# A change to a kernel

A Trainium2 kernel in raw Bass. Each change is traced through the code before it is run; then its result is given, and at the end why.

## The inputs

From the reference program:

~~~python
kernel_name = 'mk_flamingo_gated_d1_seqx_r8_40e133'
~~~

The reference program's inputs, by name, type and shape:

~~~text
x: float32 [32, 128, 128]
ctx_1024: float32 [32, 128, 128]
g_xattn: float32 [1]
g_ffn: float32 [1]
L0_xattn_Wq_w: float32 [128, 128]
L0_xattn_Wq_b: float32 [128]
L0_xattn_Wk_w: float32 [128, 128]
L0_xattn_Wk_b: float32 [128]
L0_xattn_Wv_w: float32 [128, 128]
L0_xattn_Wv_b: float32 [128]
L0_xattn_Wo_w: float32 [128, 128]
L0_xattn_Wo_b: float32 [128]
L0_ffn_norm_scale: float32 [128]
L0_ffn_w_router: float32 [8, 128]
L0_ffn_w_up: float32 [8, 704, 128]
L0_ffn_w_down: float32 [8, 128, 352]
~~~

## The kernel

This version passes the check below. Parts that the changes do not touch are left out, as marked.

~~~python
import concourse.bass as bass
import numpy as np
from concourse import mybir
from contextlib import ExitStack
F32 = mybir.dt.float32
BF16 = mybir.dt.bfloat16
U32 = mybir.dt.uint32
I32 = mybir.dt.int32
ALU = mybir.AluOpType
ACT = mybir.ActivationFunctionType
AX = mybir.AxisListType
B, S, D = 32, 128, 128
NH, DK = 16, 8
NI = NH // 2
E, H = 8, 352
CH = 4
NCH = B // CH
# ... lines 18 to 25 left out
HC = -(-H // 128)
EW = 2 * H + HC * D
CAP = B * S + 128
TRASH = E * CAP
TILE_BITS = (TRASH // 128).bit_length()
SLOTS = 128 * 2 ** TILE_BITS
R = 8
NT = -(-(2 * B * S + E * 127) // 128)
NT += -NT % R
RW = 132
NCA = 3 * 128
WARM1, WARM2, WARM3, WARM4 = 24, 2, 16, 4
# ... lines 38 to 43 stand in the diff
PAD_ROW = B * S
SCORE_SCALE = float(1.0 / np.sqrt(np.float32(DK)))
def counts(value):
    return not isinstance(value, int) or value > 0
def apart(eng, sem):
    eng.sem_inc(sem, 1)
class Chain:
    def __init__(self, eng, sem, base):
        self.eng, self.sem, self.base, self.n = eng, sem, base, 0
    def link(self, ins):
        self.n += 1
        ins.then_inc(self.sem, 1)
        self.eng.wait_ge(self.sem, self.base + self.n)
def flamingo(nc, x, ctx_in, gates, consts, wqk, bqk, wv, bvb, wo, bob, nscale, wr, wup, wdn, tokrow, out):
    ctx = ExitStack()
    with ctx:
        def sb(name, shape, dt=F32):
            return ctx.enter_context(nc.sbuf_tensor(name, shape, dt))
        def sem(name):
            return ctx.enter_context(nc.semaphore(name))
        slots_dram = nc.dram_tensor("slots_dram", [SLOTS, RW], F32, kind="Internal").ap()
        con = sb("con", [128, 5 * 128 + 64 + 2 + 2 * NT])
        ident, cosT, sinT = con[:, 0:128], con[:, 128:256], con[:, 256:384]
# ... lines 67 to 81 left out
        ns_sb = sb("ns_sb", [128, 1])
        wr_sb = sb("wr_sb", [128, E])
        tok_sb = sb("tok_sb", [128, B, 2], U32)
        tg, silu_table = sb("tg", [128, 2]), sb("silu_table", [128, 1])
        mhalf = sb("mhalf", [128, 2, CH])
        x_sb = sb("x_sb", [128, B, D])
        ctx_sb = sb("ctx_sb", [128, 2, CH, D])
        xh = sb("xh", [128, CH, D])
# ... lines 90 to 101 left out
        on, onT = sb("on", [128, D]), sb("onT", [128, D])
# ... lines 103 to 107 left out
        fscale, fbias = sb("fscale", [128, B]), sb("fbias", [128, B])
# ... lines 109 to 121 left out
        wf_sb = sb("wf_sb", [128, E * EW])
# ... lines 123 to 135 left out
        word = sb("word", [1, NT // 4], I32)
# ... lines 137 to 140 left out
        xs = sb("xs", [128, R, RW])
        xT = sb("xT", [128, 2, 128])
        sg, hh = sb("sg", [128, 2, H]), sb("hh", [128, 2, H])
        hT = sb("hT", [128, 2, HC * 128])
        ys = sb("ys", [128, R, D])
        yi, yc = sb("yi", [128, R], U32), sb("yc", [128, R])
        bank = [ctx.enter_context(nc.psum_tensor(f"bank{i}", [128, 512], F32)) for i in range(8)]
        SB, STB, PVB, SMALL, HB, PR = bank[0:2], bank[2:4], bank[4], bank[5], bank[6], bank[7]
        Y, TB = PR, HB
        heads_ps = HB[:, :].rearrange("p (h d) -> p h d", h=NH)
        mT_ps = SB[1][0:NH, 0:S]
# ... lines 152 to 163 left out
        a_tg, a_xh, a_xT, a_exp, a_aT, a_xn, a_nT, a_e = map(
            sem, ("a_tg", "a_xh", "a_xT", "a_exp", "a_aT", "a_xn", "a_nT", "a_e"))
        d_max, d_mT, d_rc, d_on, d_x1, d_q = map(sem, ("d_max", "d_mT", "d_rc", "d_on", "d_x1", "d_q"))
# ... lines 167 to 169 left out
        a_oT, pe_heads, d_bn, d_sc, d_tp, d_fs, d_ntg = map(
            sem, ("a_oT", "pe_heads", "d_bn", "d_sc", "d_tp", "d_fs", "d_ntg"))
# ... lines 172 to 175 left out
        wf_in, padded, based = sem("wf_in"), sem("padded"), [sem(f"based{i}") for i in range(2)]
        pe_cnt, pe_ts, pe_tab, d_nt, d_ts, d_tab, d_tc = map(
            sem, ("pe_cnt", "pe_ts", "pe_tab", "d_nt", "d_ts", "d_tab", "d_tc"))
        tile_in = [sem(f"tile_in{r}") for r in range(R)]
        sent = [sem(f"sent{r}") for r in range(R)]
        f_x, f_up, f_hT, f_y = map(sem, ("f_x", "f_up", "f_hT", "f_y"))
        fa_x, fa_g, fa_y, fd_i, fd_h, fd_hT = map(sem, ("fa_x", "fa_g", "fa_y", "fd_i", "fd_h", "fd_hT"))
        def tile_after(q, r, k):
            return q + (r + k) // R, (r + k) % R
        def is_tile(q, r):
            return not isinstance(q, int) or R * q + r < NT
        def there(n):
            return 0 <= n < NCH
        def real(b):
            return 0 <= b < B
        block = ctx.enter_context(nc.Block())
        @block.sync
        def _(sp):
# ... lines 194 to 224 left out
            def maxima(b):
                sp.wait_ge(d_mT, b + 1)
# ... lines 227 to 241 left out
            for dst, src in ((bv3[:, :], bvb), (bo_sb[:, :], bob), (wo_sb[:, :], wo), (ns_sb[:, :], nscale),
# ... lines 243 to 257 left out
            wf = wf_sb[:, :].rearrange("p (e w) -> p e w", e=E)
            def ffn_weights(u):
                sp.dma_start(wf[:, u, 0:2 * H], wup[:, u * 2 * H:(u + 1) * 2 * H]).then_inc(wf_in, 16)
                n = u - (E - HC)
                if n >= 0:
                    rows_n = min(128, H - 128 * n)
                    sp.dma_start(wf[0:rows_n, :, 2 * H + n * D:2 * H + (n + 1) * D],
                                 wdn[128 * n:128 * n + rows_n, :].rearrange("p (e w) -> p e w", e=E)).then_inc(wf_in, 16)
            for b in range(B):
# ... lines 267 to 284 left out
            def pads():
                sp.wait_ge(d_nt, 2)
                for e in range(E):
                    row = sp.value_load(padrow[0:1, e:e + 1], min_val=0, max_val=TRASH - 128)
                    sp.dma_start(slots_dram[bass.ds(row, 128), :], pad_sb[:, :]).then_inc(padded, 16)
            def body(q):
                for r in range(R):
                    t = R * q + r
                    if r % 2 == 0:
                        pair = sp.value_load(rows2[0:1, bass.ds(R // 2 * q + r // 2, 1)], min_val=0, max_val=4 ** TILE_BITS - 1)
                    row = ((pair >> (TILE_BITS * (r % 2))) & (2 ** TILE_BITS - 1)) * 128
                    if counts(t - R + 1):
                        sp.wait_ge(f_x, t - R + 1)
                    if counts(t - R + 1):
                        sp.wait_ge(fd_i, t - R + 1)
                    apart(sp, s_apart)
                    sp.dma_start(xs[:, r, :], slots_dram[bass.ds(row, 128), :]).then_inc(tile_in[r], 16)
                    if isinstance(q, int):
# ... lines 303 to 308 left out
            sp.wait_ge(d_tab, 1)
            sp.wait_ge(scattered[0], 16 + 128 * ((NA + 1) // 2))
            sp.wait_ge(scattered[1], 16 + 128 * (NA // 2))
            for q in range(QA):
                body(q)
            sp.wait_ge(d_tab, 2)
# ... lines 315 to 322 left out
        def _(pool):
# ... lines 324 to 351 left out
            def scatter(c, k, kk):
                if k == 0 and kk == 0:
                    slots_ready(c)
                nc.gpsimd.indirect_dma_start(
                    out=slots_dram, out_offset=bass.IndirectOffsetOnAxis(ap=slu[:, c % 2, k, kk:kk + 1], axis=0),
                    in_=xr[:, c % 2, k, kk, :], in_offset=None).then_inc(scattered[c % 2], 16)
            def scatter_between(b, c, k):
                for kk in range(2):
                    pool.wait_ge(a_exp, 4 * b + 2 + 2 * kk)
# ... lines 361 to 371 left out
            nc.gpsimd.memset(pad_sb[:, D:D + 1].bitcast(U32), PAD_ROW).then_inc(zeroed, 1)
# ... lines 373 to 385 left out
            for b in range(B):
# ... lines 387 to 413 left out
            def send(q):
                for r in range(R):
                    t = R * q + r
                    if isinstance(q, int):
                        if 14 <= t < 14 + CH:
                            scatter_both(NCH - 1, t - 14)
                    if counts(t):
                        meets = pool.value_load(order[0:1, bass.ds(t, 1)], min_val=0, max_val=16)
                        pool.wait_ge(sent[(r - 1) % R], meets + 16 * (q + (r - 1) // R + 1))
                    if r >= 2 or counts(q):
                        pool.wait_ge(sent[(r - 2) % R], meets + 16 * (q + (r - 2) // R + 1))
                    if r >= 3 or counts(q):
                        pool.wait_ge(sent[(r - 3) % R], 16 * (q + (r - 3) // R + 2))
                    pool.wait_ge(fa_y, t + 1)
                    apart(pool, p_apart)
                    nc.gpsimd.indirect_dma_start(
                        out=out.rearrange("b s d -> (b s) d"), out_offset=bass.IndirectOffsetOnAxis(ap=yi[:, r:r + 1], axis=0),
# ... lines 431 to 435 left out
            pool.wait_ge(d_tab, 1)
# ... lines 437 to 439 left out
            pool.wait_ge(d_tab, 2)
# ... lines 441 to 443 left out
        def _(act):
            def normalise(n):
# ... lines 446 to 448 left out
                for k in range(CH):
                    last = nc.scalar.activation(xh[:, k, :], x_sb[:, CH * n + k, :], ACT.Identity,
                                                bias=nmr[:, k:k + 1], scale=rs[:, k:k + 1])
                last.then_inc(a_xh, 1)
            def transposed_x(n, ps):
# ... lines 454 to 456 left out
                nc.scalar.activation(xTs[:, :], ps[:, :], ACT.Copy).then_inc(a_xT, 1)
            def transposed_ctx(n, ps):
# ... lines 459 to 462 left out
                nc.scalar.activation(cTs[:, :], ps[:, :], ACT.Copy).then_inc(a_cT, 1)
            def high(n, t, ps):
# ... lines 465 to 467 left out
                nc.scalar.activation(parts[:, t, 0, :], ps[:, :], ACT.Identity, bias=bqk_sb[:, t:t + 1])\
# ... lines 469 to 472 left out
            def values(n, ps):
# ... lines 474 to 476 left out
                nc.scalar.activation(v9[:, n % 2, :, :, 0:DK], ps[:, :].rearrange("p (k h d) -> p k h d", k=CH, h=NH),
                                     ACT.Copy).then_inc(a_v, 1)
            def exponent(b, g):
# ... lines 480 to 482 left out
                nc.scalar.activation(pt[:, 4 * g:4 * g + 4, :], STB[g % 2][:, :].rearrange("p (h s) -> p h s", h=4),
                                     ACT.Exp, scale=SCORE_SCALE).then_inc(a_exp, 1)
            def heads_out(b):
                act.wait_ge(pe_pv, 4 * b + 4)
                if b:
                    act.wait_ge(pe_heads, b)
                nc.scalar.activation(oT[:, :, :].rearrange("p g s -> p (g s)"), PVB[:, :], ACT.Copy).then_inc(a_oT, 1)
            def attended(b):
                act.wait_ge(pe_aT, b + 1)
                if b:
                    act.wait_ge(pe_o, b)
                nc.scalar.activation(onT[:, :], SMALL[:, 0:D], ACT.Copy).then_inc(a_aT, 1)
            def rows(c, batches):
                act.wait_ge(d_sc2, c + 1)
                act.wait_ge(scattered[c % 2], 16 + 128 * (c // 2))
                for k in batches:
                    last = nc.scalar.activation(xr[:, c % 2, k, :, 0:D], x_sb[:, CH * c + k:CH * c + k + 1, :].to_broadcast([128, 2, D]),
                                                ACT.Identity, bias=nb2[:, k:k + 1], scale=rs2[:, c % 2, 1, k:k + 1])
                if CH - 1 in batches:
                    last.then_inc(a_xn, 1)
            def base(c):
                act.wait_ge(d_fs, c + 1)
                for b in range(CH * c, CH * (c + 1)):
                    last = nc.scalar.activation(x_sb[:, b, :], x_sb[:, b, :], ACT.Identity,
                                                bias=fbias[:, b:b + 1], scale=fscale[:, b:b + 1])
                last.then_inc(a_base, 1)
            def rows_transposed(c):
                act.wait_ge(pe_nT, c + 1)
                if c:
                    act.wait_ge(pe_r, c)
                nc.scalar.activation(nTs[:, :], (PR, HB)[c // (NCH - 1)][:, :], ACT.Identity, scale=ns_sb[:, 0:1]).then_inc(a_nT, 1)
            def expert_exp(c):
                act.wait_ge(d_top, c + 1)
                nc.scalar.activation(ee[:, :, :], sub[:, :, :], ACT.Exp).then_inc(a_e, 1)
# ... lines 517 to 522 stand in the diff
            act.dma_start(gate_sb[:, :], gates).then_inc(g_in, 16)
            normalise(0)
            act.wait_ge(g_in, 16)
            nc.scalar.activation(tg[:, :], gate_sb[:, :], ACT.Tanh).then_inc(a_tg, 1)
            transposed_x(0, HB)
            transposed_ctx(0, PR)
            act.wait_ge(c_in, 16 * NW0)
            normalise(1)
            high(0, 0, STB[0])
            act.wait_ge(w2_in, 16 * NW2)
            values(0, SMALL)
# ... lines 534 to 536 left out
            transposed_ctx(1, PR)
            middle(0, 1)
            act.wait_ge(zeroed, 2)
            act.wait_ge(a_mk, 1)
            stack_k_rest((1, 4))
            act.wait_ge(p_lk, 1)
            stack_k_rest((2,))
            high(1, 0, HB)
            high(1, 1, PR)
            middle(1, 0)
            for b in range(B):
                c, u = b // CH, b % CH
                if real(b - 1):
                    heads_out(b - 1)
# ... lines 551 to 556 stand in the diff
                if u == 1 and there(c + 2):
                    transposed_x(c + 2, PR)
                if u == 2 and there(c + 2):
                    high(c + 2, 0, PR)
                if u == 3 and there(c + 2):
                    high(c + 2, 1, PR)
                if u == 2 and there(c - 1) and c < NCH - 1:
                    rows(c - 1, (2, 3))
                if u == 2 and c == NCH - 1:
                    rows_transposed(c - 1)
                if real(b):
                    exponent(b, 2)
                if real(b - 1):
                    attended(b - 1)
# ... lines 571 to 575 left out
                    normalise(c + 2)
                if u == 1 and there(c + 2):
                    transposed_ctx(c + 2, PR)
                if u == 1 and there(c - 1):
                    rows(c - 1, (0, 1))
                if u == 1 and c == NCH - 1:
                    rows(c - 1, (2, 3))
                if u == 2 and there(c - 1) and c < NCH - 1:
                    rows_transposed(c - 1)
                if u == 3 and c == NCH - 1:
# ... lines 586 to 600 stand in the diff
                if counts(t - 1):
                    act.wait_ge(fd_h, t - 1)
                nc.scalar.activation(sg[:, r % 2, :], bank[2 * (r % 2)][:, 0:H], ACT.Silu).then_inc(fa_g, 1)
            def result(q, r):
                t = R * q + r
                act.wait_ge(f_y, t + 1)
                if counts(q):
                    act.wait_ge(sent[r], 16 * (q + 1))
# ... lines 609 to 614 stand in the diff
                    rows(NCH - 1, (2, 3))
                if t == 5:
                    rows_transposed(NCH - 1)
                if t == 7:
# ... lines 619 to 632 stand in the diff
                        routing(R * q + r)
                    if is_tile(*tile_after(q, r, 3)):
                        rows_up(*tile_after(q, r, 3))
                    if is_tile(*tile_after(q, r, 2)):
                        gate(*tile_after(q, r, 2))
                    result(q, r)
            for q in range(QA):
                body(q)
            with act.Fori(QA, NT // R - 1) as q:
                body(q)
            body(NT // R - 1)
        @block.vector
        def _(dve):
            bias = Chain(dve, d_bo, 0)
            def bias_high():
                dve.wait_ge(pe_bo, 1)
                bias.link(nc.vector.tensor_tensor(bop[:, 0, :], SB[1][0:3, 0:D], bo_sb[:, :], ALU.add))
# ... lines 650 to 654 left out
            def bias_rows():
                bias.link(nc.vector.tensor_scalar(bop[:, 0, :], bhigh[:, 0, :], ident[0:3, 0:1], None, ALU.mult))
                bias.link(nc.vector.scalar_tensor_tensor(bop[:, 1, :], bhigh[:, 1, :], ident[0:3, 1:2], bop[:, 0, :],
                                                         ALU.mult, ALU.add))
                nc.vector.scalar_tensor_tensor(bop3[:, :], bhigh[:, 2, :], ident[0:3, 2:3], bop[:, 1, :], ALU.mult, ALU.add)\
# ... lines 660 to 699 left out
            def remainder(n, t, ps):
# ... lines 701 to 703 left out
                nc.vector.scalar_tensor_tensor(r1[:, t, :], ps[:, :], bqk_sb[:, t:t + 1], parts[:, t, 0, :],
                                               ALU.add, ALU.subtract).then_inc((d_rq, d_rk)[t], 1)
            def maximum(b, g):
# ... lines 707 to 710 left out
                nc.vector.tensor_reduce(nmx[:, b % 2, at:at + 4], SB[g % 2][:, :].rearrange("p (h s) -> p h s", h=4),
                                        AX.X, ALU.max, negate=True).then_inc(d_max, 1)
# ... lines 713 to 717 left out
            def maximum_low(b):
                dve.wait_ge(d_mh, b + 1)
                nc.vector.tensor_tensor(mTs[:, b % 2, 1, :], mT_ps, mTs[:, b % 2, 0, :], ALU.subtract).then_inc(d_mT, 1)
# ... lines 721 to 723 left out
            def divide(b):
                if b:
                    dve.wait_ge(pe_aT, b)
                dve.wait_ge(d_rc, b + 1)
                nc.vector.tensor_tensor(on[:, :].rearrange("p (h d) -> p h d", h=NH), heads_ps[:, :, 0:DK],
                                        rc[:, :].unsqueeze(2).to_broadcast([128, NH, DK]), ALU.mult).then_inc(d_on, 1)
            def add_attention(b):
                dve.wait_ge(pe_o, b + 1)
                dve.wait_ge(a_xh, b // CH + 1)
                nc.vector.scalar_tensor_tensor(x_sb[:, b, :], SMALL[:, D:2 * D], tg[:, 0:1], x_sb[:, b, :],
# ... lines 734 to 784 left out
            def place_rows(c):
# ... lines 786 to 790 left out
                nc.vector.tensor_copy(xr[:, c % 2, :, :, D:D + 1].bitcast(U32), tok_sb[:, CH * c:CH * c + CH, :].unsqueeze(3))
# ... lines 792 to 798 left out
            def probabilities(c, step):
# ... lines 800 to 805 left out
                if step == 2:
                    dve.wait_ge(d_pr, 2 * c + 2)
                    nc.vector.scalar_tensor_tensor(xr[:, c % 2, :, :, D + 1], ee[:, :, 0:2], tg[:, 1:2],
# ... lines 809 to 811 left out
            def tiles_counted(p):
                dve.wait_ge(pe_cnt, p + 1)
                n = (NA, NCH)[p]
# ... lines 815 to 836 left out
            def tiles_taken(p):
                n = TILES[p]
                m = (NA, NCH)[p]
# ... lines 840 to 852 left out
            def tiles_listed(p):
                n, t = TILES[p], TILE0[p]
                lo, hi = (0, TA // 4 - 1) if p == 0 else (TA // 4 - 1, NT // 4)
                dve.wait_ge(pe_tab, p + 1)
# ... lines 857 to 863 left out
                first, low = TB[0:1, TABLE + 2 * n:TABLE + 3 * n], TB[0:1, TABLE + 3 * n:TABLE + 4 * n]
                high = TB[0:1, TABLE + 4 * n:TABLE + 5 * n]
                nc.vector.tensor_scalar(firsts[:, 2 + t:2 + t + n], first, 16.0, None, ALU.mult)
# ... lines 867 to 875 left out
                nc.vector.scalar_tensor_tensor(word[:, lo:hi], w3[:, lo:hi], float(8 ** 4), w4[:, lo:hi], ALU.mult, ALU.add)\
                    .then_inc(d_tab, 1)
# ... lines 878 to 883 left out
            nc.vector.memset(xr[:, :, :, :, D + 2:RW], 0.0).then_inc(d_zero, 1)
# ... lines 885 to 908 left out
            nc.vector.tensor_copy(identb, ident)
# ... lines 910 to 927 left out
            remainder(1, 1, PR)
            shift(2)
            dve.wait_ge(scattered[1], 16)
            for b in range(B):
# ... lines 932 to 950 left out
                if real(b - 1):
                    divide(b - 1)
                if u == 2 and there(c + 2):
                    remainder(c + 2, 0, PR)
                if u == 3 and there(c + 2):
                    remainder(c + 2, 1, PR)
# ... lines 957 to 975 left out
                    statistics(c + 3)
                if u == 3 and there(c + 3):
                    variance(c + 3)
                if real(b + 2):
                    maximum_high(b + 2)
                    maximum_low(b + 2)
                if u == 1 and there(c + 2):
                    rotate_q(c + 2)
                if u == 0 and there(c - 2):
                    take_positions(c - 2)
# ... lines 986 to 1000 stand in the diff
                if u == 3 and there(c + 3):
                    widen(c + 3)
                if real(b - 1):
# ... lines 1004 to 1010 stand in the diff
                dve.wait_ge(tile_in[r], 16 * (q + 1))
                if counts(q):
                    dve.wait_ge(sent[r], 16 * (q + 1))
                nc.vector.tensor_copy(yi[:, r:r + 1], xs[:, r, D:D + 1].bitcast(U32))
                nc.vector.tensor_copy(yc[:, r:r + 1], xs[:, r, D + 1:D + 2]).then_inc(fd_i, 1)
            def hidden(q, r):
                t = R * q + r
                dve.wait_ge(fa_g, t + 1)
                dve.wait_ge(f_up, 2 * t + 2)
                if counts(t - 1):
                    dve.wait_ge(f_hT, t - 1)
                nc.vector.tensor_tensor(hh[:, r % 2, :], sg[:, r % 2, :], bank[2 * (r % 2) + 1][:, 0:H], ALU.mult)\
                    .then_inc(fd_h, 1)
            def hidden_down(q, r):
                t = R * q + r
                dve.wait_ge(f_hT, t + 1)
# ... lines 1027 to 1034 stand in the diff
                if t == 1:
                    scales2(c)
                if t == 7:
                    take_scores(c)
                    choose_values(c)
                if t == 8:
                    choose_experts(c)
                if t == 9:
                    choose_masks(c)
                    choose_sum(c)
                if t == 11:
                    take_positions(c)
                    probabilities(c, 0)
                    place_rows(c)
                if t == 12:
                    probabilities(c, 1)
                    place(c)
                if t == 13:
                    probabilities(c, 2)
                    place_numbers(c)
                if t == 15:
                    tiles_counted(1)
                if t == 17:
                    tiles_spread(1)
                if t == 18:
                    tiles_taken(1)
                if t == 20:
# ... lines 1062 to 1081 stand in the diff
                        routing(R * q + r)
                    if is_tile(*tile_after(q, r, 2)):
                        hidden(*tile_after(q, r, 2))
                    if is_tile(*tile_after(q, r, 3)):
                        result_rows(*tile_after(q, r, 3))
                    if is_tile(*tile_after(q, r, 1)):
                        hidden_down(*tile_after(q, r, 1))
            for q in range(QA):
                body(q)
            with dve.Fori(QA, NT // R - 1) as q:
# ... lines 1092 to 1094 left out
        def _(pe):
            mm = nc.tensor.matmul
            def keep_warm(ps, n):
                for _ in range(n):
                    mm(ps[:, :], warm[:, 0:128], warm[:, :], start=True, stop=True)
            def transposes_x(n, ps):
# ... lines 1101 to 1103 left out
                for k in range(CH):
                    last = nc.tensor.transpose(ps[:, k * S:(k + 1) * S], xh[:, k, :], ident)
                last.then_inc(pe_xT, 1)
            def transposes_ctx(n, ps):
# ... lines 1108 to 1110 left out
                for k in range(CH):
                    last = nc.tensor.transpose(ps[:, k * S:(k + 1) * S], ctx_sb[:, n % 2, k, :], ident)
                last.then_inc(pe_cT, 1)
            def project_q(n, ps):
# ... lines 1115 to 1117 left out
                mm(ps[:, :], wqk_sb[:, 0, :], qa[:, :], start=True, stop=False)
                mm(ps[:, :], wqk_sb[:, 1, :], qb[:, :], start=False, stop=True).then_inc(pe_q, 1)
            def project_k(n, ps):
# ... lines 1121 to 1123 left out
                if n >= 3:
                    pe.wait_ge(a_nT, n - 2)
                mm(ps[:, :], wqk_sb[:, 2, :], ka[:, :], start=True, stop=False)
                mm(ps[:, :], wqk_sb[:, 3, :], kb[:, :], start=False, stop=True).then_inc(pe_k, 1)
            def project_v(n, ps):
# ... lines 1129 to 1131 left out
                for k in range(CH):
                    last = mm(ps[:, k * D:(k + 1) * D], cTs[:, k * S:(k + 1) * S], wv_sb[:, :], start=True, stop=True)
                last.then_inc(pe_v, 1)
            def scores(b, g):
# ... lines 1136 to 1138 left out
                if 4 * b + g > 1:
                    pe.wait_ge(d_max, 4 * b + g - 1)
                if g == 1 and b:
                    pe.wait_ge(d_mT, b)
                for k in range(4):
                    i, row = 4 * (g // 2) + k, (g % 2) * 64
                    last = mm(SB[g % 2][:, k * S:(k + 1) * S], qs[row:row + ROWS, c % NST, i, t0:t0 + S],
                              ks[row:row + ROWS, c % NST, i, t0:t0 + S], start=True, stop=True)
                last.then_inc(pe_s, 1)
            def scores_by_key(b, g):
# ... lines 1149 to 1151 left out
                if 4 * b + g > 1:
                    pe.wait_ge(a_exp, 4 * b + g - 1)
                for k in range(4):
                    i, row = 4 * (g // 2) + k, (g % 2) * 64
                    last = mm(STB[g % 2][:, k * S:(k + 1) * S], ks[row:row + 64, c % NST, i, t0:t0 + S],
                              qs[row:row + 64, c % NST, i, t0:t0 + S], start=True, stop=True)
                last.then_inc(pe_st, 1)
            def weighted_values(b, g):
                c = b // CH
                if g == 0:
                    pe.wait_ge(a_v, c + 1)
                    if b:
                        pe.wait_ge(a_oT, b)
                pe.wait_ge(a_exp, 4 * b + g + 1)
                for k in range(4):
                    last = mm(PVB[32 * k:32 * k + DK + 1, g * S:(g + 1) * S], v9[:, c % 2, b % CH, 4 * g + k, :],
                              pt[:, 4 * g + k, :], start=True, stop=True)
                last.then_inc(pe_pv, 1)
            def heads_by_query(b):
                pe.wait_ge(a_oT, b + 1)
                if b:
                    pe.wait_ge(d_on, b)
                c, u = b // CH, b % CH
                if u == 3 and there(c - 1) and c < NCH - 1:
                    pe.wait_ge(d_sc, c)
                if u == 2 and c == NCH - 1:
                    pe.wait_ge(d_sc, c)
                if u == 3 and c == NCH - 1:
# ... lines 1180 to 1190 stand in the diff
                for g in range(NH // 4):
                    last = nc.tensor.transpose(HB[:, g * S:(g + 1) * S], oT[:, g, :], ident)
                last.then_inc(pe_heads, 1)
            def transpose_maximum(b):
                pe.wait_ge(d_max, 4 * b + 4)
                nc.tensor.transpose(mT_ps, nmx[:, b % 2, :], ident).then_inc(pe_mT, 1)
            def transpose_attended(b):
                pe.wait_ge(d_on, b + 1)
                if b:
                    pe.wait_ge(d_x1, b)
                nc.tensor.transpose(SMALL[:, 0:D], on[:, :], ident).then_inc(pe_aT, 1)
            def project_out(b):
                pe.wait_ge(a_aT, b + 1)
                mm(SMALL[:, D:2 * D], onT[:, :], wo_sb[:, :], start=True, stop=False)
                mm(SMALL[:, D:2 * D], onesb[0:3, :], bop3[:, :], start=False, stop=True).then_inc(pe_o, 1)
            def transpose_rows(c):
                pe.wait_ge(a_xn, c + 1)
                if c == NCH - 1:
                    pe.wait_ge(d_tp, c)
                pe.wait_ge(d_rq, min(c + 4, NCH))
                pe.wait_ge(d_rk, min(c + 3, NCH))
                pe.wait_ge(a_v, min(c + 3, NCH))
                for k in range(CH):
                    last = nc.tensor.transpose((PR, HB)[c // (NCH - 1)][:, k * S:(k + 1) * S], xr[:, c % 2, k, 0, 0:D], ident)
                last.then_inc(pe_nT, 1)
            def router(c, b):
                pe.wait_ge(a_nT, c + 1)
                pe.wait_ge(d_on, min(b, B))
                if c:
                    pe.wait_ge(d_tp, c)
                for k in range(CH):
                    last = mm(HB[:, k * E:(k + 1) * E], nTs[:, k * S:(k + 1) * S], wr_sb[:, :], start=True, stop=True)
                last.then_inc(pe_r, 1)
            def positions(c, b):
                pe.wait_ge(d_mb, c + 1)
                pe.wait_ge(d_on, min(b, B))
                for k in range(CH):
                    dst = HB[:, 64 + k * E:64 + (k + 1) * E]
                    mm(dst, upperb, mb[:, k, :], start=True, stop=False)
                    for kk in range(k):
                        mm(dst, onesb, mb[:, kk, :], start=False, stop=False)
                    last = mm(dst, onesb, carry[:, c, :], start=False, stop=True)
                last.then_inc(pe_pos, 1)
            def count_rows(p, b):
                pe.wait_ge(d_slot, (NA, NCH)[p])
                pe.wait_ge(d_on, min(b, B))
                n = (NA, NCH)[p]
                for k in range(n):
                    mm(TB[0:E, COUNT + k:COUNT + k + 1], carry[:, k + 1, :], onesb[:, 0:1], start=True, stop=True)
                mm(TB[0:1, PADS:PADS + E], onesb[:, 0:1], carry[:, n, :], start=True, stop=True).then_inc(pe_cnt, 1)
            def count_tiles(p, b):
                pe.wait_ge(d_nt, p + 1)
                pe.wait_ge(d_on, min(b, B))
                mm(TB[0:E, PREFIX:PREFIX + 1], upper[0:E, 0:E], ntf[:, :], start=True, stop=True).then_inc(pe_ts, 1)
            def list_tiles(p, b):
                pe.wait_ge(d_ts, p + 1)
# ... lines 1247 to 1252 stand in the diff
            transposes_x(0, HB)
            transposes_ctx(0, PR)
            pe.wait_ge(w2_in, 16 * NW2)
            mm(SB[1][0:3, 0:D], bv3[:, :], wo_sb[:, :], start=True, stop=True).then_inc(pe_bo, 1)
            keep_warm(SB[0], WARM2)
            pe.wait_ge(w_in, 16 * NW1)
            project_v(0, SMALL)
            project_q(0, STB[0])
            project_k(0, STB[1])
            pe.wait_ge(a_xT, 1)
            transposes_x(1, HB)
            pe.wait_ge(a_cT, 1)
            transposes_ctx(1, PR)
            keep_warm(SB[0], WARM3)
# ... lines 1267 to 1269 left out
            project_k(1, PR)
            keep_warm(SB[0], WARM4)
# ... lines 1272 to 1275 left out
            for g in range(4):
                scores(0, g)
                keep_warm(STB[0], 1)
            transpose_maximum(0)
            for g in range(4):
                scores(1, g)
                keep_warm(STB[0], 1)
            transpose_maximum(1)
            pe.wait_ge(cast, 1)
            for b in range(B):
                c, u = b // CH, b % CH
                if real(b):
                    scores_by_key(b, 0)
                    scores_by_key(b, 1)
                if real(b + 2):
                    scores(b + 2, 0)
# ... lines 1292 to 1297 stand in the diff
                    transposes_x(c + 2, PR)
                if u == 2 and there(c + 2):
                    project_q(c + 2, PR)
                if u == 3 and there(c + 2):
                    project_k(c + 2, PR)
                if u == 2 and c == NCH - 1:
                    transpose_rows(c - 1)
                if real(b):
                    weighted_values(b, 0)
                    scores_by_key(b, 2)
                    scores_by_key(b, 3)
                if real(b + 2):
                    scores(b + 2, 2)
# ... lines 1311 to 1322 stand in the diff
                    router(c - 1, b)
                if u == 3 and c == NCH - 1:
# ... lines 1325 to 1335 stand in the diff
                    weighted_values(b, 3)
                if real(b + 2):
# ... lines 1338 to 1410 stand in the diff
                    if isinstance(q, int):
                        routing(R * q + r)
                    if r == 4:
                        w = experts_from(2 * q + 1)
                    down(q, r, w[r % 4])
                    if is_tile(*tile_after(q, r, 1)):
                        transpose_hidden(*tile_after(q, r, 1))
                    if is_tile(*tile_after(q, r, 4)):
                        transpose_tile(*tile_after(q, r, 4))
                    if is_tile(*tile_after(q, r, 3)):
                        up(*tile_after(q, r, 3), w[r % 4 + 3])
# ... lines 1422 to 1426 left out
def lay_out(inp):
    f = np.float32
    half = D // 2
# ... lines 1430 to 1436 left out
    theta = f(10000.0) ** (f(-2.0) * np.arange(half, dtype=f) / f(D))
# ... lines 1438 to 1444 left out
        np.broadcast_to(np.tile(np.arange(E, dtype=f), CH), (128, CH * E)),
        np.broadcast_to(np.tile(np.arange(E, dtype=f) * f(CAP), CH), (128, CH * E)),
# ... lines 1447 to 1449 left out
    tok = np.repeat((np.arange(B)[None, :] * S + grid[:, None])[:, :, None], 2, axis=2)
# ... lines 1451 to 1453 left out
    return dict(
# ... lines 1455 to 1459 left out
        wup=a["L0_ffn_w_up"].transpose(2, 0, 1).reshape(D, E * 2 * H),
        wdn=a["L0_ffn_w_down"].transpose(2, 0, 1).reshape(H, E * D),
        tokrow=tok.astype(np.uint32))
def kernel(**inputs):
# ... lines 1464 to 1471 left out
    args["out"] = nc.dram_tensor("out_0", (B, S, D), F32, kind="ExternalOutput").ap()
# ... lines 1473 to 1475 left out
~~~

## The check

Each version is built for the chip and then run in the instruction-level simulator with its race detector on. The run must end, and the outputs must be finite and agree with the reference within bounds. A version can fail by a data race, a semaphore race, a deadlock, NaN or inf, wrong values, a read of memory that it has not written, or a refusal by the build. The simulator fills memory that was never written with NaN and refuses most reads of bytes that still belong to an earlier tile.

## Change 1, to the kernel above

~~~diff
--- before.py
+++ after.py
@@ -38,6 +38,7 @@
 NA = 5
 TA = (2 * NA * CT - E * 127) // 128 // R * R
 TILE0, TILES = (0, TA), (TA, NT - TA)
+COUNTED, SPREAD, LISTED = CH * (NA + 1) + 2, CH * (NA + 1) + 3, CH * (NA + 2) + 1
 QA = TA // R
 COUNT, PADS, PREFIX, TABLE = 384, 392, 400, 128
 NEVER = 99.0
@@ -517,6 +518,15 @@
             def stack_k_rest(combos):
                 for m in combos:
                     act.dma_start(ks[m:128:SLOT, 0, :, :], parts[:, 1, COMBO_K[m], :]).then_inc(stack_in[0], 16)
+            def rows_up(q, r):
+                t = R * q + r
+                early = isinstance(q, int) and t < 2
+                act.wait_ge(f_x, 2 if early else t + 1)
+                if counts(2 * (t - 1)):
+                    act.wait_ge(f_up, 2 * (t - 1))
+                ps = PR[:, 128 * t:128 * t + 128] if early else bank[4][:, 0:128]
+                nc.scalar.activation(xT[:, r % 2, :], ps, ACT.Identity, scale=ns_sb[:, 0:1])\
+                    .then_inc(fa_x, 1)
             act.dma_start(con[:, 0:NCA], consts[:, 0:NCA]).then_inc(c_in, 16)
             act.dma_start(wqk_sb[:, :, :], wqk).then_inc(c_in, 16)
             act.dma_start(bqk_sb[:, :], bqk).then_inc(c_in, 16)
@@ -551,6 +561,9 @@
                 if real(b):
                     exponent(b, 0)
                     exponent(b, 1)
+                if b == B - 1:
+                    rows_up(0, 0)
+                    rows_up(0, 1)
                 if u == 0 and there(c + 1):
                     middle(c + 1, 1)
                     values(c + 1, PR)
@@ -586,15 +599,8 @@
                     expert_exp(c - 1)
                 if u == 3 and there(c + 2):
                     middle(c + 2, 0)
-                if u == 3 and there(c - 1):
+                if u == 3 and there(c - 1) and c < NCH - 1:
                     base(c - 1)
-            def rows_up(q, r):
-                t = R * q + r
-                act.wait_ge(f_x, t + 1)
-                if counts(2 * (t - 1)):
-                    act.wait_ge(f_up, 2 * (t - 1))
-                nc.scalar.activation(xT[:, r % 2, :], bank[4][:, 0:128], ACT.Identity, scale=ns_sb[:, 0:1])\
-                    .then_inc(fa_x, 1)
             def gate(q, r):
                 t = R * q + r
                 act.wait_ge(f_up, 2 * t + 1)
@@ -609,6 +615,8 @@
                 act.wait_ge(fd_i, t + 1)
                 nc.scalar.activation(ys[:, r, :], Y[:, 0:D], ACT.Identity, scale=yc[:, r:r + 1]).then_inc(fa_y, 1)
             def routing(t):
+                if t == 1:
+                    base(NCH - 2)
                 if t == 2:
                     rows(NCH - 1, (0, 1))
                 if t == 3:
@@ -619,14 +627,12 @@
                     base(NCH - 1)
                 if t == 9:
                     expert_exp(NCH - 1)
-            heads_out(B - 1)
-            rows_up(0, 0)
-            attended(B - 1)
-            rows_up(0, 1)
             nc.scalar.activation(silu_table[:, :], tg[:, 0:1], ACT.Silu)
             gate(0, 0)
+            heads_out(B - 1)
             rows_up(0, 2)
             gate(0, 1)
+            attended(B - 1)
             def body(q):
                 for r in range(R):
                     if isinstance(q, int):
@@ -986,15 +992,14 @@
                 if u == 3 and there(c - 1) and c < NCH - 1:
                     take_scores(c - 1)
                 if u == 2 and c == NCH - 1:
-                    dve.wait_ge(pe_tab, 1)
                     take_scores(c - 1)
                 if u == 3 and c == NCH - 1:
                     take_positions(c - 1)
-                if b == CH * (NA + 1) + 2:
+                if b == COUNTED:
                     tiles_counted(0)
-                if b == CH * (NA + 2) + 1:
+                if b == SPREAD:
                     tiles_spread(0)
-                if b == CH * (NA + 2) + 2:
+                if b == LISTED:
                     tiles_listed(0)
                 if real(b - 1):
                     add_attention(b - 1)
@@ -1004,7 +1009,7 @@
                     statistics1(b - 1)
                 if u == 0 and there(c - 1):
                     statistics2(c - 1)
-                if b == CH * (NA + 2) + 1:
+                if b == SPREAD:
                     tiles_taken(0)
             def result_rows(q, r):
                 t = R * q + r
@@ -1027,8 +1032,9 @@
                 if counts(t - 1):
                     dve.wait_ge(f_y, t - 1)
                 nfull = H // 128 * 128
-                nc.vector.tensor_copy(hT[:, r % 2, 0:nfull], bank[5][:, 0:nfull])
-                nc.vector.tensor_copy(hT[0:H - nfull, r % 2, nfull:nfull + 128], bank[5][0:H - nfull, nfull:nfull + 128])\
+                ps = PR if isinstance(q, int) and t == 0 else bank[5]
+                nc.vector.tensor_copy(hT[:, r % 2, 0:nfull], ps[:, 0:nfull])
+                nc.vector.tensor_copy(hT[0:H - nfull, r % 2, nfull:nfull + 128], ps[0:H - nfull, nfull:nfull + 128])\
                     .then_inc(fd_hT, 1)
             def routing(t):
                 c = NCH - 1
@@ -1062,20 +1068,20 @@
                     tiles_listed(1)
             probabilities(NCH - 2, 0)
             place_rows(NCH - 2)
+            hidden(0, 0)
             sums(B - 1)
+            divide(B - 1)
+            hidden_down(0, 0)
             probabilities(NCH - 2, 1)
             place(NCH - 2)
-            divide(B - 1)
             probabilities(NCH - 2, 2)
             place_numbers(NCH - 2)
             for r in range(3):
                 result_rows(0, r)
+            hidden(0, 1)
             add_attention(B - 1)
             statistics1(B - 1)
             statistics2(NCH - 1)
-            hidden(0, 0)
-            hidden(0, 1)
-            hidden_down(0, 0)
             def body(q):
                 for r in range(R):
                     if isinstance(q, int):
@@ -1180,11 +1186,11 @@
                     pe.wait_ge(d_tp, c)
                 if u == 0 and there(c - 2):
                     pe.wait_ge(d_tp, c - 1)
-                if b == CH * (NA + 1) + 2:
+                if b == COUNTED:
                     pe.wait_ge(d_nt, 1)
-                if b == CH * (NA + 2) + 1:
+                if b == SPREAD:
                     pe.wait_ge(d_tc, 3)
-                if b == CH * (NA + 2) + 2:
+                if b == LISTED:
                     pe.wait_ge(d_tab, 1)
                 if b == 0:
                     pe.wait_ge(d_rq, 2)
@@ -1247,6 +1253,63 @@
                 pe.wait_ge(d_on, min(b, B))
                 mm(TB[0:1, TABLE:TABLE + 5 * TILES[p]], ones[0:E, 0:1], tabv[p][:, :, :].rearrange("p a t -> p (a t)"),
                    start=True, stop=True).then_inc(pe_tab, 1)
+            def experts_from(n):
+                w = pe.value_load(word[0:1, bass.ds(n, 1)], min_val=0, max_val=8 ** 7 - 1)
+                return [((w >> (3 * r)) & 7) * EW for r in range(7)]
+            def transpose_tile(q, r):
+                t = R * q + r
+                early = isinstance(q, int) and t < 2
+                pe.wait_ge(tile_in[r], 16 * (q + 1))
+                if isinstance(q, int) and t == 2:
+                    pe.wait_ge(a_oT, B)
+                elif not early:
+                    pe.wait_ge(fa_x, t)
+                ps = PR[:, 128 * t:128 * t + 128] if early else bank[4][:, 0:128]
+                nc.tensor.transpose(ps, xs[:, r, 0:D], ident).then_inc(f_x, 1)
+            def up(q, r, w):
+                t = R * q + r
+                pe.wait_ge(fa_x, t + 1)
+                if counts(t - 1):
+                    pe.wait_ge(fd_h, t - 1)
+                mm(bank[2 * (r % 2)][:, 0:H], xT[:, r % 2, :], wf_sb[:, bass.ds(w + H, H)], start=True, stop=True)\
+                    .then_inc(f_up, 1)
+                mm(bank[2 * (r % 2) + 1][:, 0:H], xT[:, r % 2, :], wf_sb[:, bass.ds(w, H)], start=True, stop=True)\
+                    .then_inc(f_up, 1)
+            def transpose_hidden(q, r):
+                t = R * q + r
+                pe.wait_ge(fd_h, t + 1)
+                if counts(t):
+                    pe.wait_ge(fd_hT, t)
+                ps = PR if isinstance(q, int) and t == 0 else bank[5]
+                for n in range(HC):
+                    w = min(128, H - 128 * n)
+                    last = nc.tensor.transpose(ps[0:w, 128 * n:128 * n + 128], hh[:, r % 2, 128 * n:128 * n + w], ident)
+                last.then_inc(f_hT, 1)
+            def down(q, r, w):
+                t = R * q + r
+                pe.wait_ge(fd_hT, t + 1)
+                if counts(t):
+                    pe.wait_ge(fa_y, t)
+                for n in range(HC):
+                    wide = min(128, H - 128 * n)
+                    last = mm(Y[:, 0:D], hT[0:wide, r % 2, 128 * n:128 * n + 128],
+                              wf_sb[0:wide, bass.ds(w + 2 * H + n * D, D)], start=(n == 0), stop=(n == HC - 1))
+                last.then_inc(f_y, 1)
+            def routing(t):
+                if t == 4:
+                    transpose_rows(NCH - 1)
+                if t == 6:
+                    router(NCH - 1, B)
+                if t == 10:
+                    positions(NCH - 1, B)
+                if t == 14:
+                    count_rows(1, B)
+                if t == 16:
+                    count_tiles(1, B)
+                if t == 19:
+                    list_tiles(1, B)
+                if t == 28:
+                    pe.wait_ge(d_tab, 2)
             pe.wait_ge(d_warm, 1)
             keep_warm(SB[0], WARM1)
             pe.wait_ge(c_in, 16 * NW0)
@@ -1292,6 +1355,13 @@
                     scores(b + 2, 1)
                 if real(b - 1):
                     heads_by_query(b - 1)
+                if b == B - 1:
+                    pe.wait_ge(a_nT, NCH - 1)
+                    pe.wait_ge(d_tab, 1)
+                    pe.wait_ge(wf_in, 16 * (E + HC))
+                    first = experts_from(0)
+                    transpose_tile(0, 0)
+                    transpose_tile(0, 1)
                 if u == 0 and there(c + 1):
                     project_v(c + 1, PR)
                 if u == 1 and there(c + 2):
@@ -1311,12 +1381,21 @@
                     scores(b + 2, 3)
                 if real(b):
                     weighted_values(b, 1)
+                if b == B - 2:
+                    pe.wait_ge(d_max, 4 * B)
+                    keep_warm(SB[0], 4)
+                if b == B - 1:
+                    pe.wait_ge(d_mT, B)
+                    up(0, 0, first[0])
+                    pe.wait_ge(a_exp, 4 * B)
                 if real(b - 1):
                     transpose_attended(b - 1)
                 if u == 1 and there(c + 2):
                     transposes_ctx(c + 2, PR)
                 if u == 2 and there(c - 1) and c < NCH - 1:
                     transpose_rows(c - 1)
+                if b == SPREAD:
+                    count_tiles(0, b)
                 if u == 3 and there(c - 1) and c < NCH - 1:
                     router(c - 1, b)
                 if u == 2 and c == NCH - 1:
@@ -1325,11 +1404,9 @@
                     positions(c - 1, b)
                 if u == 0 and there(c - 2):
                     positions(c - 2, b)
-                if b == CH * (NA + 1) + 2:
+                if b == COUNTED:
                     count_rows(0, b)
-                if b == CH * (NA + 2) + 1:
-                    count_tiles(0, b)
-                if b == CH * (NA + 2) + 2:
+                if b == LISTED:
                     list_tiles(0, b)
                 if real(b):
                     weighted_values(b, 2)
@@ -1338,73 +1415,15 @@
                     transpose_maximum(b + 2)
                 if real(b - 1):
                     project_out(b - 1)
-            pe.wait_ge(d_tab, 1)
-            pe.wait_ge(wf_in, 16 * (E + HC))
-            def experts_from(n):
-                w = pe.value_load(word[0:1, bass.ds(n, 1)], min_val=0, max_val=8 ** 7 - 1)
-                return [((w >> (3 * r)) & 7) * EW for r in range(7)]
-            def transpose_tile(q, r):
-                t = R * q + r
-                pe.wait_ge(tile_in[r], 16 * (q + 1))
-                if counts(t):
-                    pe.wait_ge(fa_x, t)
-                nc.tensor.transpose(bank[4][:, 0:128], xs[:, r, 0:D], ident).then_inc(f_x, 1)
-            def up(q, r, w):
-                t = R * q + r
-                pe.wait_ge(fa_x, t + 1)
-                if counts(t - 1):
-                    pe.wait_ge(fd_h, t - 1)
-                mm(bank[2 * (r % 2)][:, 0:H], xT[:, r % 2, :], wf_sb[:, bass.ds(w + H, H)], start=True, stop=True)\
-                    .then_inc(f_up, 1)
-                mm(bank[2 * (r % 2) + 1][:, 0:H], xT[:, r % 2, :], wf_sb[:, bass.ds(w, H)], start=True, stop=True)\
-                    .then_inc(f_up, 1)
-            def transpose_hidden(q, r):
-                t = R * q + r
-                pe.wait_ge(fd_h, t + 1)
-                if counts(t):
-                    pe.wait_ge(fd_hT, t)
-                for n in range(HC):
-                    w = min(128, H - 128 * n)
-                    last = nc.tensor.transpose(bank[5][0:w, 128 * n:128 * n + 128], hh[:, r % 2, 128 * n:128 * n + w], ident)
-                last.then_inc(f_hT, 1)
-            def down(q, r, w):
-                t = R * q + r
-                pe.wait_ge(fd_hT, t + 1)
-                if counts(t):
-                    pe.wait_ge(fa_y, t)
-                for n in range(HC):
-                    wide = min(128, H - 128 * n)
-                    last = mm(Y[:, 0:D], hT[0:wide, r % 2, 128 * n:128 * n + 128],
-                              wf_sb[0:wide, bass.ds(w + 2 * H + n * D, D)], start=(n == 0), stop=(n == HC - 1))
-                last.then_inc(f_y, 1)
-            def routing(t):
-                if t == 4:
-                    transpose_rows(NCH - 1)
-                if t == 6:
-                    router(NCH - 1, B)
-                if t == 10:
-                    positions(NCH - 1, B)
-                if t == 14:
-                    count_rows(1, B)
-                if t == 16:
-                    count_tiles(1, B)
-                if t == 19:
-                    list_tiles(1, B)
-                if t == 28:
-                    pe.wait_ge(d_tab, 2)
-            first = experts_from(0)
+            up(0, 1, first[1])
             heads_by_query(B - 1)
-            transpose_tile(0, 0)
+            transpose_tile(0, 2)
+            transpose_hidden(0, 0)
             transpose_attended(B - 1)
-            transpose_tile(0, 1)
-            up(0, 0, first[0])
+            up(0, 2, first[2])
+            transpose_tile(0, 3)
             project_out(B - 1)
-            transpose_tile(0, 2)
-            up(0, 1, first[1])
             pe.wait_ge(d_x1, B)
-            transpose_hidden(0, 0)
-            transpose_tile(0, 3)
-            up(0, 2, first[2])
             def body(q):
                 w = experts_from(2 * q)
                 for r in range(R):
~~~

### Trace

1. Hunks in order.
 - Constants: `COUNTED, SPREAD, LISTED` = 26, 27, 29 with CH=4, NA=5 (before: 26, 29, 30).
 - ACT `rows_up` moves up. For tiles 0 and 1 it reads PR (bank 7) and waits `f_x` 2; it is called at b=31 after `exponent(b, 1)`.
 - ACT `base(6)` moves from the loop into `routing(1)`.
 - ACT tail: `heads_out(31)` and `attended(31)` move around `gate(0, 0)`, `rows_up(0, 2)`, `gate(0, 1)`.
 - DVE: `dve.wait_ge(pe_tab, 1)` goes; table steps take the new b values; `hidden_down(0, 0)` reads PR; the tail is reordered.
 - PE `heads_by_query` waits use the new constants.
 - PE tile functions move above the loop. `transpose_tile` writes PR for t<2, and `transpose_hidden` writes PR for t=0.
 - PE at b=31: waits on `a_nT`, `d_tab`, `wf_in`, then two tile transposes.
 - PE at b=30: a `d_max` wait and `keep_warm(SB[0], 4)`. At b=31: a `d_mT` wait, `up(0, 0)` into banks 0 and 1, and `pe.wait_ge(a_exp, 4 * B)`.
 - PE: `count_tiles(0)` sits ahead of the router at b=27; the tail is reordered.

2. Table steps. Does moving `count_tiles(0)` to b=27 put two engines on HB at once? PE at b=27 issues `count_tiles(0, 27)`, then `router(5, 27)`, both into bank 6. DVE at b=27 runs `take_scores(5)` and then `tiles_spread(0)`. The head of `take_scores` is left out; if it waits for that router, the prefix read follows both PE writes. The next printed HB write on PE is `heads_by_query(27)`, which waits `d_sc` 6 and `d_tc` 3. Nothing printed breaks here.

3. `list_tiles(0, 29)` waits `d_on` 29, so `divide(28)` has read HB. `heads_by_query(29)`, called at b=30, waits `d_tab` 1, so `tiles_listed(0)` has finished reading. The removed `pe_tab` wait kept `take_scores(6)` at b=30 apart from a list matmul in that same iteration. The list matmul is now at b=29, ahead of the heads of b=29, so that reason has gone. Closed.

4. Tile transposes at b=31. Is PR free? Its last earlier user is `transpose_rows(6)` at b=30, as `6 // 7` = 0 selects PR. ACT reads it in `rows_transposed(6)`, the seventh `a_nT` increment, and PE waits `a_nT` 7. Both transposes complete before ACT reads, because `act.wait_ge(f_x, 2 if early else t + 1)` asks for 2. PE's next PR write is `transpose_hidden(0, 0)`, behind `fd_h` 1, which comes behind `up(0, 0)` and `up(0, 1)` on PE; the latter waits `fa_x` 2, so both PR reads are done. Closed.

5. Data for tile 0: `tile_in[0]` 16 follows the SP load, which waits `d_tab` 1 and the scatters of chunks 0 to 4. The SP and pool loop bodies are left out, so when chunk 4 is scattered cannot be read here.

6. Banks 0 and 1. `keep_warm(SB[0], 4)` at b=30 waits `d_max` 128, so every row maximum has been read. `transpose_maximum(31)` at b=29 already waits for that value. `up(0, 0)` writes bank 1 behind `d_mT` 32, after `maximum_low(31)` read `mT_ps`. Closed by `pe.wait_ge(d_mT, B)`.

7. Next is `pe.wait_ge(a_exp, 4 * B)` in the same block. B=32, so the value is 128. `exponent(b, g)` increments `a_exp` once, and there are four calls per b, so 128 needs all of them, `exponent(31, 3)` included. The uses agree: `weighted_values(b, g)` waits `4 * b + g + 1`, which is 128 for (31, 3).

8. PE order at b=31 around that wait: `scores_by_key(31, 0)` and `(31, 1)`, `heads_by_query(30)`, the tile transposes, `weighted_values(31, 0)`, `scores_by_key(31, 2)` and `(31, 3)`, `weighted_values(31, 1)`, `up(0, 0)`, the wait for 128, and only then `if real(b - 1): transpose_attended(b - 1)`, that is `transpose_attended(30)`. This last one makes the 31st `pe_aT` increment, as calls 0 to 29 give 30.

9. ACT order at b=31: `heads_out(30)`, `exponent(31, 0)`, `exponent(31, 1)`, `rows_up(0, 0)`, `rows_up(0, 1)`, `exponent(31, 2)`, then `attended(30)`. `attended` begins with `act.wait_ge(pe_aT, b + 1)`, here 31. Where is `exponent(31, 3)`? The old lines 551 to 570 are all printed across the listing and the hunk: calls with g = 0, 1 and 2, then `attended(b - 1)` at line 570. Lines 576 to 600 are printed too and hold no `exponent`. The only unprinted part of the loop is 571 to 575, after `attended`, so the g=3 call can stand only there. The diff does not touch those lines.

10. Could `exponent(31, 3)` start ahead of `attended(30)`? Each engine has its own instruction stream, and the Trainium skill's PSUM page states that the ScalarE queue is strict FIFO. The wait is an instruction of that same stream. So ACT stops at `pe_aT` 31 with `a_exp` at 127, having done (31, 2).

11. Can anything else raise either semaphore? `pe_aT` is incremented only in `transpose_attended`, and PE is stopped ahead of call 30. `a_exp` is incremented only in `exponent`. PE waits for 128 with 127 there; ACT waits for 31 with 30 there. Before the change, PE met no wait for `a_exp` 128 until `weighted_values(31, 3)`, which comes after `transpose_attended(30)`, so the cycle is new.

12. Remaining places. `up(0, 1)` writes banks 2 and 3 after the loop, behind `weighted_values(31, 3)` and so behind `a_exp` 128. `transpose_tile(0, 2)` into bank 4 waits `a_oT` 32, so `heads_out(31)` has read PVB. `transpose_hidden(0, 1)` into bank 5 comes after `d_x1` 32. Moving `base(6)` to `routing(1)` leaves its `d_fs` wait in place. None of these is reached.

13. Weighing: the cycle between PE at `a_exp` 128 and ACT at `pe_aT` 31 depends on program order alone, not on timing, so it is met on every schedule. No race stands out in the printed lines ahead of it. The forecast is a hang in loop iteration b=31.

Verdict before the run: it deadlocks (chance of passing: 4 in 100).

### Result

The version deadlocked.

~~~text
DeadlockException: Deadlock detected!
simulate(): machine quiescent with 6 timeline(s) still parked — deadlock:
  Core 0: ACT waits for PE, PE waits for ACT.
  The program has branches, so an instruction said to be still to come may never run.
  Core 0: ACT is stuck at I-3329 (EventSemaphore, just before kernel.py:495): pe_aT (Sem139) is 30 and must be >= 31. PE I-9063 (Matmult, kernel.py:1207) would add 1, but comes 1 instruction after I-9062, where PE is stuck; 1 more instruction would add to it.
  Core 0: PE is stuck at I-9062 (EventSemaphore, just before kernel.py:1207): a_exp (Sem149) is 127 and must be >= 128. ACT I-3333 (Activation, kernel.py:484) would add 1, but comes 3 instructions after I-3329, where ACT is stuck.
  Core 0: PL is stuck at I-1536 (RegisterMove, just before kernel.py:356): a_exp (Sem149) is 127 and must be >= 128. ACT I-3333 (Activation, kernel.py:484) would add 1, but comes 3 instructions after I-3329, where ACT is stuck.
  Core 0: DVE is stuck at I-5272 (TensorTensor, kernel.py:789): pe_pos (Sem145) is 6 and must be >= 7. PE I-9079 (Matmult, kernel.py:1238) would add 1, but comes 16 instructions after I-9062, where PE is stuck; 1 more instruction would add to it.
  Core 0: SP is stuck at I-475 (DMACopy, kernel.py:235): a_base (Sem188) is 6 and must be >= 7. ACT I-3363 (Activation, kernel.py:507) would add 1, but comes 24 instructions after I-3329, where ACT is stuck; 1 more instruction would add to it.
~~~

## Trying a fix

Steps 8 to 11 found this: PE stands at `a_exp` 127 of 128, ACT at `pe_aT` 30 of 31. PL, DVE and SP queue behind. The repair needs no new order: banks 2 and 3 are already guarded by `weighted_values(31, 3)`, so the early wait goes.

~~~diff
--- before.py
+++ after.py
@@ -1388,5 +1388,4 @@
                     pe.wait_ge(d_mT, B)
                     up(0, 0, first[0])
-                    pe.wait_ge(a_exp, 4 * B)
                 if real(b - 1):
                     transpose_attended(b - 1)
~~~

PE can now issue `transpose_attended(30)`, so ACT passes `attended(30)` and reaches `exponent(31, 3)`. `up(0, 0)` touches only banks 0 and 1, and `up(0, 1)` still follows the wait for 128 inside `weighted_values(31, 3)`. The reordered tails close on paper. The remaining risk is a second fault hidden behind the first, chiefly where SP waits for `a_base` 7 among left-out lines, now that `base(6)` runs in `routing(1)`. That seems the smaller likelihood. Chance of passing: 86 in 100.

The patched version passed the check.

The run confirms that the cycle is gone and that no second fault shows in the simulator, the forecast's risk at SP's wait for `a_base` 7 included; the patched version was not run on a chip. The patch cures the fault: it adds no order and gives up none of the change's early work. `up(0, 1, first[1])` keeps its protection through `weighted_values(31, 3)`.

## Why change 1 failed

The rule comes from code and message: an engine stopped at a wait does not reach a later increment in its own stream. Before the change, PE made the `pe_aT` increment first and asked for the last `a_exp` count only in `weighted_values(31, 3)`.

A chip would likely hang too (not run): the Trainium skill's page on debugging hangs lists an unsatisfiable set of semaphore waits as a cause.

The trace in hindsight. The forecast of a deadlock was right. Steps 7 to 11 decided it, and they hold.

Step 9 rested on left-out lines and placed `exponent(31, 3)` by elimination after `attended(30)`. The message bears that order out. Step 2 left open the unprinted head of `take_scores`, and step 5 the left-out scatter order. The message reports no fault at either place, and PE had passed both tile transposes, so the loads of step 5 had landed. The patched version keeps the table moves and passes, so the simulator accepts them there.

The trace named no second fault, and the run of the patched version showed none.

To carry over. When a change adds a wait for another engine's count, or moves one earlier, list what that engine must pass before the increment that completes the count, and check that none of it needs, directly or through a third engine, an instruction behind the new wait.
